# A change to a kernel

A Trainium2 kernel in raw Bass for eight cores. Each change is traced through the code before it is run; then its result is given, and at the end why.

## The inputs

From the reference program:

~~~python
kernel_name = 'mk_macaron_d2_jaxref_2048_c76ac6'
~~~

The reference program's inputs, by name, type and shape, before any split over the cores:

~~~text
L0_attn_x: float32 [8, 2048, 2048]
L0_attn_B: float32 [1024, 2048]
L0_attn_C: float32 [2048, 1024]
L0_attn_D: float32 [2048]
L0_ffn_w_gate_up: float32 [16384, 2048]
L0_ffn_w_down: float32 [2048, 8192]
L1_attn_W_in_x: float32 [512, 2048]
L1_attn_W_in_z: float32 [512, 2048]
L1_attn_conv_w: float32 [512, 1, 4]
L1_attn_conv_b: float32 [512]
L1_attn_W_param: float32 [1152, 512]
L1_attn_W_dt: float32 [32, 128]
L1_attn_b_dt: float32 [32]
L1_attn_A_log: float32 [32, 16]
L1_attn_D: float32 [512]
L1_attn_W_out: float32 [2048, 512]
L1_ffn_select_weight: float32 [8, 2048, 8]
L1_ffn_select_mean_diff: float32 [8, 2048]
L1_ffn_imp_center: float32 [8]
L1_ffn_imp_slope: float32 [8]
L1_ffn_lora_update: float32 [8, 2048, 8]
L1_ffn_lora_degen: float32 [8, 2048, 8]
L1_ffn_bias_w: float32 [8, 2048]
L1_ffn_debias_w: float32 [8, 2048]
~~~

## The kernel

This version passes the check below. Parts that the changes do not touch are left out, as marked.

~~~python
import numpy as np
import concourse.bass as bass
import concourse.mybir as mybir
from concourse.alu_op_type import AluOpType as OP
from concourse.bass_utils import run_bass_kernel_spmd
F32 = mybir.dt.float32
BF16 = mybir.dt.bfloat16
I32 = mybir.dt.int32
AF = mybir.ActivationFunctionType
AX = mybir.AxisListType.X
D = 2048
T = 2048
NK = 16
TC = 512
NW = 6
NW1 = 192
EPS = 1e-5
NC = 34
BYDVE = (0, 3, 6, 9, 12, 15)
BYPOOL = (1, 2, 4, 5, 7, 8, 10, 11, 13, 14)
class Ffn:
    def __init__(self, units, parts, first, c0=0, cn=TC, prev=None):
        self.units = units
        self.parts = parts
        self.nq = len(parts)
        self.first = first
        self.c0, self.cn = c0, cn
        self.prev = prev
        self.nslots = self.nq * 24
        self.n0 = self.m0 = self.g0 = 0
    def jp(self, q, r):
        if self.first:
            if q == 0 and r < 6:
                return r % 3, r // 3
            return 8 * q + r // 2, r % 2
        return 16 * self.parts[q] + r, 0
    def hcol(self, q, r):
        jp, tt = self.jp(q, r)
        return ((jp % 8) * 2 + tt if self.first else r) * TC
    def done2(self, jp):
        return self.n0 + (jp + 4 if jp < 3 else 2 * jp + 2)
    def m_of(self, q, d, tt):
        if self.first:
            return self.m0 + q * 32 + (d // 2) * 4 + tt * 2 + d % 2
        return self.m0 + q * 16 + d
    def before(self, q, d, tt):
        if q > 0:
            return self.m_of(q - 1, d, tt) + 1
        if self.prev is not None:
            return self.prev.m_of(self.prev.nq - 1, d, tt) + 1
        return 0
class Att:
    def __init__(self, unit, a):
        self.units = [unit]
        self.a = a
        self.nslots = 16
        self.g0 = 0
class Unit:
    def __init__(self, X, XB, L):
        self.X = X
        self.XB = XB
        self.L = L
class Task:
    def __init__(self, kind, start, n, **kw):
        self.kind = kind
        self.start = start
        self.n = n
        self.p = kw
class K:
    def __init__(self, nc, dram):
        self.nc = nc
        self.dr = dram
        self.t, self.v, self.s = nc.tensor, nc.vector, nc.scalar
        self.g, self.q = nc.gpsimd, nc.sync
        self.memory()
        self.semaphores()
        self.schedule()
    def memory(self):
        nc = self.nc
        A = nc.alloc_sbuf_tensor
        self.X = [A(f"X{i}", [128, NK * TC], F32) for i in range(3)]
        self.XB = [A(f"XB{i}", [128, NK * TC], BF16) for i in range(3)]
# ... lines 83 to 101 left out
        self.ps = [nc.alloc_psum_tensor(f"ps{i}", [128, 512], F32) for i in range(8)]
        C = self.CON
# ... lines 104 to 126 left out
        wb = ws.ap().bitcast(BF16)
        self.XC = ws[:, 0:2060].rearrange("p (b c) -> p b c", b=4)
        self.UA = ws[:, 2060:4108].rearrange("p (b c) -> p b c", b=4)
        self.XAB = wb[:, 8216:10264].rearrange("p (b c) -> p b c", b=4)
# ... lines 131 to 149 left out
    def semaphores(self):
        S = self.nc.alloc_semaphore
# ... lines 152 to 184 left out
        self.s_sp1, self.s_sp2, self.s_sp, self.s_d1 = S("sp1"), S("sp2"), S("sp"), S("d1")
        self.s_db, self.s_pb, self.s_pc, self.s_ab = S("db"), S("pb"), S("pc"), S("ab")
        self.s_b1, self.s_b2, self.s_sc, self.s_hc = S("b1"), S("b2"), S("sc"), S("hc")
        self.s_y1, self.s_y2, self.s_yb = S("y1"), S("y2"), S("yb")
        self.s_ao, self.s_aadd = S("ao"), S("aadd")
    def schedule(self):
        L = {n: i for i, n in enumerate(
            ["1.0", "1.1", "1.2", "2.0", "2.1", "3.0", "3.1", "2.2", "1.3", "2.3", "3.2", "3.3"])}
        P, Q, R = 0, 1, 2
# ... lines 194 to 214 left out
        def res(p, tt=0):
            return lambda d: (self.s_res, p.m_of(p.nq - 1, d, tt) + 1)
        def ares(p):
            return lambda d: (self.s_ares, 16 * p.a + d + 1)
        def load(i):
            return lambda d: (self.s_xl[i][d // 4], 16)
        def reload(i):
            return lambda d: (self.s_xr[i][d // 4], 16)
        def fadd(F):
            return lambda d: (self.s_fadd, 16 * F + d + 1)
        def aadd(U):
            return lambda d: (self.s_aadd, 16 * U + d + 1)
        def upd(p):
            return (self.s_up, p.n0 + p.nq * 16)
        T_ = []
        def stats(role, added, start, X, XB, ready, free, dps, **kw):
# ... lines 231 to 233 left out
            T_.append(Task("st", start, 16 // dps + (1 if added else 0), pe=1, role=role, X=X, XB=XB,
# ... lines 235 to 238 left out
                           S=self.nstat, guard=list(self.guard), **kw))
            p = T_[-1].p
            p["tail"] = kw.get("U") == 3 or kw.get("F") == 7
            p["xb0"] = 16 * p["kx"] - (8 if kw.get("F") == 7 else 0)
            p["sb"] = (0, 1) if kw.get("U") == 3 else (6, 7)
            if p["tail"]:
                p["beside"] = 4
            return p
        self.guard = []
        def ln(name, start, X, XB, ready, free, dps, dpn):
            p = stats("ln", name not in ("1.0", "1.1", "1.2"), start, X, XB, ready, free, dps,
                      L=L[name])
            T_.append(Task("lnn", start, 1 + 16 // dpn, pe=-1, L=L[name], X=X, XB=XB, dpn=dpn,
                           free=free, added=p["added"], k=p["k"], ks=p["ks"], S=p["S"],
                           sb=p["sb"], tail=False))
            self.guard = [(self.s_xn, 16 * L[name] + 16)]
        def ffn1(F, start, X, XB, ready, free, dps, added):
            p = stats("f", added, start, X, XB, ready, free, dps, F=F)
            T_.append(Task("f", 0, 7, pe=-1, F=F, X=X, XB=XB))
            if added:
                self.guard = [(self.s_fs, 4 * F + 4)]
        def layer1(u, start, X, XB, ready, free, dps, nxt):
            add = u < 3
            ffn1(2 * u, start, X, XB, ready, free, dps, add)
            p = stats("a", add, 0, X, XB, fadd(2 * u), [(self.s_ah, 4 * u + 2)], 4, U=u)
            T_.append(Task("an", 0, 1, pe=-1, added=add, k=p["k"], ks=p["ks"], S=p["S"],
                           sb=p["sb"], tail=p["tail"]))
            T_.append(Task("a", 0, 15, U=u, X=X, XB=XB, xb0=p["xb0"]))
            self.guard = [(self.s_zt, 4 * u + 4)]
            ffn1(2 * u + 1, 0, X, XB, aadd(u), [(self.s_zp, 4 * u + 4)], 4, add)
            T_.append(Task("out", 0, 1, F=2 * u + 1, X=X, u=u, nxt=nxt))
        pro = -14
        ln("1.0", pro, P, 0, load(P), [], 4, 4)
        ln("1.1", pro, Q, 1, load(Q), [], 4, 8)
        T_.append(Task("sel", 5, 4))
        ln("1.2", 16, R, 2, load(R), [(self.s_wst, 32)], 4, 4)
        ln("2.0", f2.g0, P, 0, res(f01, 0), [upd(f01)], 4, 4)
        ln("2.1", f2.g0, Q, 1, res(f01, 1), [upd(f01)], 4, 4)
        T_.append(Task("con", f2.g0 + 40, 8))
        ln("3.0", a0.g0 + 9, P, 0, ares(a0), [(self.s_st, 8)], 2, 2)
        ln("3.1", a1.g0 + 9, Q, 1, ares(a1), [(self.s_st, 16)], 2, 4)
        ln("2.2", g0.g0 + 10, R, 2, res(f2), [upd(f2)], 4, 4)
        T_.append(Task("spill", g0.g0 + 10, 1, L=L["2.2"]))
        layer1(0, g0.g0 + 89, P, 0, res(g0), [upd(g0)], 2, 3)
        ln("1.3", g1.g0 + 64, P, 0, reload(P), [(self.s_ah, 4)], 4, 4)
        layer1(1, g1.g0 + 89, Q, 1, res(g1), [upd(g1)], 2, 2)
        ln("2.3", f3.g0 + 89, P, 0, res(f3), [upd(f3)], 2, 2)
        ln("3.2", a2.g0 + 9, Q, 2, ares(a2), [(self.s_st, 24)], 2, 2)
        ln("3.3", a3.g0 + 11, P, 0, ares(a3), [(self.s_st, 32)], 2, 4)
        layer1(2, g2.g0 + 89, Q, 2, res(g2), [upd(g2)], 2, None)
        layer1(3, g3.g0 + 89, P, 0, res(g3), [upd(g3)], 2, None)
        self.lst_f = {x.p["F"]: 16 * x.p["k"] + 16 for x in T_
                      if x.kind == "st" and x.p["role"] == "f"}
        self.tasks = T_
        self.pro = pro
        self.unit_of_f3 = f3
    def background(self, of, pe=False):
        def begin(task):
            return of[task.kind](task) if task.kind in of else iter(())
        slot = self.pro
        early, done = None, 0
        for i, task in enumerate(self.tasks):
            while slot < task.start:
                yield
                slot += 1
            made = begin(task) if early is None else early
            steps = task.n + (task.p.get("pe", 0) if pe else 0)
            nxt = self.tasks[i + 1] if i + 1 < len(self.tasks) else task
            beside = nxt.p.get("beside", 0) if nxt is not task else 0
            first, early, done = done, None, 0
            for z in range(first, steps):
                next(made, None)
                if steps - z <= beside:
                    if early is None:
                        early = begin(nxt)
                    next(early, None)
                    done += 1
                yield
                slot += 1
            assert next(made, self) is self, task.kind
    def squares(self, p, d):
        if p["tail"]:
            return self.XB[1], d * TC
        return self.SQ, ((16 * p["k"] + d) % 4) * TC
    def copied(self, p, d):
        if p["role"] == "a" and p["tail"]:
            if d % 2:
                return self.s_xba, d // 2 + 1
            return self.s_xb, p["xb0"] + d // 2 + 1
        return self.s_xb, p["xb0"] + d + 1
    def xpb(self, U, b):
        return self.ps[(2, 3, 4, 5)[b] if U == 3 else 4 + b]
    def zpb(self, U, b):
        return self.ps[(6, 7, 2, 3)[b] if U == 3 else 4 + b]
    def fob(self, F, d):
        return 4 + (d % 3 if F >= 6 else d % 4)
    def w_pe(self):
        w = self.wpe
        self.wpe += 1
        slot = w % NW
        if w < NW1:
            self.t.wait_ge(self.s_w[slot], 16 * (w // NW + 1))
        else:
            self.t.wait_ge(self.s_wb[slot], 16 * ((w - NW1) // NW + 1))
        return self.WR[:, slot * 2048:(slot + 1) * 2048]
    def bank(self, b, sem, val):
        if self.bk[b] is not None:
            self.t.wait_ge(*self.bk[b])
        self.bk[b] = (sem, val)
        return self.ps[b]
    def pe(self):
        t = self.t
        self.wpe = 0
        self.wgu = {}
        self.bk = [None] * 8
        t.wait_ge(self.s_con, 5)
        t.transpose(self.ps[4][:, 0:16], self.TM[0:16, 0:128],
                    self.ID[0:16, 0:16]).then_inc(self.s_e16, 1)
        self.bk[4] = (self.s_m16, 1)
        bg = self.background({"st": self.pe_st, "f": self.pe_f, "a": self.pe_a,
                              "sel": self.pe_sel, "con": self.pe_con}, pe=True)
        for _ in range(-self.pro):
            next(bg)
        for p in self.passes:
            for s in range(p.nslots):
                if isinstance(p, Ffn):
                    q, r = divmod(s, 24)
                    if r < 16:
                        self.pe_up(p, q, r)
                    else:
                        self.pe_down(p, q, r - 16)
                elif s < 8:
                    self.pe_state(p, s)
                else:
                    self.pe_cout(p, s - 8)
                next(bg)
        for _ in bg:
            pass
    def pe_up(self, p, q, r):
        t = self.t
        jp, tt = p.jp(q, r)
        n = p.n0 + q * 16 + r
        u = p.units[tt]
        c0, cn = p.c0, p.cn
        XB = self.XB[u.XB]
        if tt == 0:
            self.wgu[jp] = [self.w_pe()]
        wg = self.wgu[jp][0]
        b = (n % 2) * 2
        ps = self.bank(b, self.s_silu, n + 1)
        for k in range(NK):
            if jp == 0:
                t.wait_ge(self.s_xn, 16 * u.L + k + 1)
            mm = t.matmul(ps[:, 0:cn], wg[:, k * 128:(k + 1) * 128],
                          XB[:, k * TC + c0:k * TC + c0 + cn], start=(k == 0), stop=(k == NK - 1))
        mm.then_inc(self.s_gate, 1)
        if tt == 0:
            self.wgu[jp].append(self.w_pe())
        wu = self.wgu[jp][1]
        ps = self.bank(b + 1, self.s_h, n + 1)
        for k in range(NK):
            mm = t.matmul(ps[:, 0:cn], wu[:, k * 128:(k + 1) * 128],
                          XB[:, k * TC + c0:k * TC + c0 + cn], start=(k == 0), stop=(k == NK - 1))
        mm.then_inc(self.s_up, 1)
    def pe_down(self, p, q, j):
        t = self.t
        H = self.H
        nh = p.n0 + (q + 1) * 16
        if p.first:
            w2 = self.w_pe()
            for i, (tt, dd) in enumerate(((0, 0), (0, 1), (1, 0), (1, 1))):
                d = 2 * j + dd
                m = p.m_of(q, d, tt)
                ps = self.bank(m % 4, self.s_res, m + 1)
                if j == 0 and i == 0:
                    t.wait_ge(self.s_h, nh - 1)
# ... lines 415 to 423 left out
        for dd in range(2):
# ... lines 425 to 427 left out
            if d == 0:
                t.wait_ge(self.s_h, nh - 1)
            ps = self.bank(m % 4, self.s_res, m + 1)
            for ib in range(16):
                if d == 0 and ib == 15:
# ... lines 433 to 436 left out
    def pe_state(self, p, nb):
        t = self.t
        u = p.units[0]
        XB = self.XB[u.XB]
        i = p.a * 8 + nb
        w = self.w_pe()
        ps = self.bank(nb % 4, self.s_tanh, i + 1)
        for k in range(NK):
            if nb == 0:
                t.wait_ge(self.s_xn, 16 * u.L + k + 1)
            mm = t.matmul(ps[:], w[:, k * 128:(k + 1) * 128],
                          XB[:, k * TC:(k + 1) * TC], start=(k == 0), stop=(k == NK - 1))
        mm.then_inc(self.s_st, 1)
    def pe_cout(self, p, j):
        t = self.t
        h0 = (p.a % 2) * 8 * TC
        w = self.w_pe()
        for dd in range(2):
            d = 2 * j + dd
            i = p.a * 16 + d
            ps = self.bank(d % 4, self.s_ares, i + 1)
            for nb in range(8):
                if d == 0:
                    t.wait_ge(self.s_tanh, p.a * 8 + nb + 1)
                mm = t.matmul(ps[:], w[:, dd * 1024 + nb * 128: dd * 1024 + (nb + 1) * 128],
                              self.H[:, h0 + nb * TC: h0 + (nb + 1) * TC],
                              start=(nb == 0), stop=(nb == 7))
            mm.then_inc(self.s_at, 1)
    def pe_st(self, task):
        t, p = self.t, task.p
        XB, k = self.XB[p["XB"]], p["k"]
        yield
        if p["role"] == "f":
            yield from self.pe_fst(p)
            return
        if p["added"]:
            for _ in range(16 // p["dps"]):
                yield
            b4 = self.bank(6, self.s_vt, p["S"] + 1)
            t.wait_ge(self.s_sx, 15 * p["ks"] + 15)
            t.matmul(b4[:], self.ONEF[:], self.MT[:], start=True, stop=True).then_inc(self.s_lq, 1)
            b5 = self.bank(7, self.s_vt, p["S"] + 1)
            t.wait_ge(self.s_pq, 15 * k + 15)
            t.matmul(b5[:], self.ONEF[:], self.VT[:], start=True, stop=True).then_inc(self.s_lq, 1)
            return
        b4 = self.bank(p["sb"][0], self.s_vt, p["S"] + 1)
        b5 = self.bank(p["sb"][1], self.s_vt, p["S"] + 1)
        if p["tail"]:
            xw = [self.w_pe(), self.w_pe()]
            xps = [self.bank(2 + b, self.s_xe, 13 + b) for b in range(2)]
        second = p["role"] == "ln" and p["L"] == 1
        if p["S"] == 0:
            t.wait_ge(self.s_con, 5)
        for d in range(16):
            i = 16 * k + d
            if second and d == 0:
                yield
                yield
                yield
            t.wait_ge(*self.copied(p, d))
            t.matmul(b4[:], self.ONES[:], XB[:, d * TC:(d + 1) * TC],
                     start=(d == 0), stop=(d == 15))
            t.wait_ge(self.s_sq, i + 1)
            sq, c = self.squares(p, d)
            t.matmul(b5[:], self.ONES[:], sq[:, c:c + TC],
                     start=(d == 0), stop=(d == 15)).then_inc(self.s_lst, 1)
            if p["tail"]:
                for b in range(2):
                    mm = t.matmul(xps[b][:], xw[b][:, d * 128:(d + 1) * 128],
                                  XB[:, d * TC:(d + 1) * TC], start=(d == 0), stop=(d == 15))
                    if d == 15:
                        mm.then_inc(self.s_xp, 1)
            if d % p["dps"] == p["dps"] - 1 and d < 15 and not second:
                yield
    def pe_fst(self, p):
        t = self.t
        XB, F, k, dps = self.XB[p["XB"]], p["F"], p["k"], p["dps"]
        bs = [self.bank(4, self.s_fc, NC * F + 8), self.bank(5, self.s_fc, NC * F + 8)]
        grp = 4 if p["tail"] else 8
        for d in range(16):
            if not p["added"]:
                i = 16 * k + d
                t.wait_ge(self.s_sq, i + 1)
                sq, c0 = self.squares(p, d)
                for g in range(4):
                    c = c0 + g * 128
                    mm = t.matmul(bs[g // 2][:, 280 + g % 2:281 + g % 2], sq[:, c:c + 128],
                                  self.ONES[:, 0:1], start=(d == 0 and g % 2 == 0), stop=False)
                mm.then_inc(self.s_lst, 1)
            if d % grp == grp - 1:
                if d // grp % (8 // grp) == 0:
                    w = self.w_pe()
                for b in range(d - grp + 1, d + 1):
                    kk = b % 8
                    t.wait_ge(*self.copied(p, b))
                    for g in range(4):
                        c = b * TC + g * 128
                        mm = t.matmul(bs[g // 2][:, (g % 2) * 137:(g % 2) * 137 + 137],
                                      XB[:, c:c + 128], w[:, kk * 137:(kk + 1) * 137],
                                      start=(b == 0 and g % 2 == 0 and p["added"]),
                                      stop=(b == 15 and g % 2 == 1 and not p["added"]))
                if d % 8 == 7:
                    mm.then_inc(self.s_ah, 1)
            if d % dps == dps - 1 and d < 15:
                yield
        if p["added"]:
            yield
            t.wait_ge(self.s_pq, 15 * k + 15)
            for g in range(4):
                t.matmul(bs[g // 2][:, 280 + g % 2:281 + g % 2], self.VT[:, g * 128:(g + 1) * 128],
                         self.ONEF[:, 0:1], start=False, stop=(g % 2 == 1)).then_inc(self.s_fs, 1)
    def pe_sel(self, task):
        t = self.t
        t.wait_ge(self.s_sel, 48)
        b6 = self.bank(6, self.s_cc, 8)
        for k in range(NK):
            mm = t.matmul(b6[:, 0:136], self.ONEF[:], self.WF[:, k], start=(k == 0),
                          stop=(k == NK - 1))
        mm.then_inc(self.s_cw, 1)
        yield
        b7 = self.bank(7, self.s_cc, 3)
        for k in range(NK):
            mm = t.matmul(b7[:, 0:16], self.WF[:, k, 0:128], self.MDF[:, k], start=(k == 0),
                          stop=(k == NK - 1))
        mm.then_inc(self.s_cw, 1)
        t.wait_ge(self.s_cq, 1)
        for k in range(NK):
            mm = t.matmul(b6[:, 140:148], self.ONEF[:], self.SQM[:, k], start=(k == 0),
                          stop=(k == NK - 1))
        mm.then_inc(self.s_cw, 1)
        t.matmul(b6[:, 148:164], self.ONEF[0:1, :], self.CSR, start=True,
                 stop=True).then_inc(self.s_cw, 1)
        yield
        yield
        b7 = self.bank(7, self.s_cc, 9)
        t.wait_ge(self.s_cc, 5)
        t.matmul(b7[:, 0:128], self.ONEF[:], self.DG, start=True, stop=True).then_inc(self.s_cw, 1)
    def pe_con(self, task):
        t = self.t
        b6 = self.bank(6, self.s_nw1, 1)
        for b in range(8):
            w = self.w_pe()
            for k in range(NK):
                mm = t.matmul(b6[:, b:b + 1], w[:, k * 128:(k + 1) * 128], self.ONES[:, 0:1],
                              start=(k == 0), stop=(k == NK - 1))
            mm.then_inc(self.s_w1, 1)
            if b < 7:
                yield
    def pe_f(self, task):
        t, p = self.t, task.p
        F = p["F"]
        yield
        b7 = self.bank(7, *((self.s_cbs, F + 1) if F < 6 else (self.s_fadd, 16 * F + 16)))
        t.wait_ge(self.s_fc, NC * F + 27)
        t.matmul(b7[:], self.ONEF[:], self.CD, start=True, stop=True).then_inc(self.s_cb, 1)
        b6 = self.bank(6, self.s_mz, F + 1)
        t.wait_ge(self.s_fc, NC * F + NC)
        for i in range(4):
            mm = t.matmul(b6[:, i * 128:(i + 1) * 128], self.FX[:, i * 128:(i + 1) * 128],
                          self.ID[:], start=True, stop=True)
        mm.then_inc(self.s_ex, 1)
        for e in range(4):
            yield
            w = self.w_pe()
            t.wait_ge(self.s_mz, F + 1)
            for dd in range(4):
                d = e * 4 + dd
                i = 16 * F + d
                ps = self.bank(self.fob(F, d), self.s_fadd, i + 1)
                t.matmul(ps[:], w[:, dd * 128:(dd + 1) * 128], self.MMX,
                         start=True, stop=True).then_inc(self.s_fo, 1)
    def pe_a(self, task):
        t, p = self.t, task.p
        U, XB = p["U"], self.XB[p["XB"]]
        for b in range(4):
            if U == 3 and b < 2:
                if b:
                    yield
                continue
            w = self.w_pe()
            ps = self.bank(4 + b if U < 3 else 2 + b, self.s_xe, 4 * U + b + 1)
            for k in range(NK):
                if b == 0:
                    t.wait_ge(self.s_xb, p["xb0"] + k + 1)
                mm = t.matmul(ps[:], w[:, k * 128:(k + 1) * 128], XB[:, k * TC:(k + 1) * TC],
                              start=(k == 0), stop=(k == NK - 1))
            mm.then_inc(self.s_xp, 1)
            if b % 2:
                yield
        for b in range(4):
            w = self.w_pe()
            ps = self.bank(4 + b if U < 3 else (6, 7, 2, 3)[b], self.s_ze, 4 * U + b + 1)
            for k in range(NK):
                mm = t.matmul(ps[:], w[:, k * 128:(k + 1) * 128], XB[:, k * TC:(k + 1) * TC],
                              start=(k == 0), stop=(k == NK - 1))
            mm.then_inc(self.s_zp, 1)
            if b % 2:
                yield
        yield
        w = self.w_pe()
        ps = self.bank(4 if U < 3 else 0, self.s_dtc, U + 1)
        for kc in range(4):
            t.wait_ge(self.s_xab, 4 * U + kc + 1)
            mm = t.matmul(ps[:], w[:, kc * 128:(kc + 1) * 128], self.XAB[:, kc],
                          start=(kc == 0), stop=(kc == 3))
        mm.then_inc(self.s_dtp, 1)
        yield
        t.wait_ge(self.s_dtc, U + 1)
        ps = self.bank(5 if U < 3 else 1, self.s_d1, U + 1)
        t.matmul(ps[0:32, :], self.WDT[:], self.DTF, start=True, stop=True).then_inc(self.s_dt, 1)
        yield
        for b in range(4):
            i = 4 * U + b
            w = self.w_pe()
            ps = self.bank(4 + (3 * b + 1) % 4, self.s_b1, i + 1)
            for kc in range(4):
                mm = t.matmul(ps[:], w[:, kc * 128:(kc + 1) * 128], self.XAB[:, kc],
                              start=(kc == 0), stop=(kc == 3))
            mm.then_inc(self.s_pb, 1)
            ps = self.bank(4 + (3 * b + 2) % 4, self.s_y1, i + 1)
            for kc in range(4):
                mm = t.matmul(ps[:], w[:, 512 + kc * 128: 512 + (kc + 1) * 128],
                              self.XAB[:, kc], start=(kc == 0), stop=(kc == 3))
            mm.then_inc(self.s_pc, 1)
            ps = self.bank(4 + (3 * b) % 4, self.s_b2, i + 1)
            t.wait_ge(self.s_d1, U + 1)
            t.matmul(ps[:], self.EHN[:, b * 128:(b + 1) * 128], self.DL,
                     start=True, stop=True).then_inc(self.s_db, 1)
            yield
        for e in range(4):
            w = self.w_pe()
            if U == 3 and e == 0:
                pss = [self.bank(d, self.s_aadd, 16 * U + d + 1) for d in range(4)]
                for kc in range(4):
                    t.wait_ge(self.s_yb, 4 * U + kc + 1)
                    for d in range(4):
                        mm = t.matmul(pss[d][:], w[:, d * 512 + kc * 128: d * 512 + (kc + 1) * 128],
                                      self.YB[:, kc], start=(kc == 0), stop=(kc == 3))
                        if kc == 3:
                            mm.then_inc(self.s_ao, 1)
                yield
                continue
            for dd in range(4):
                d = 4 * e + dd
                i = 16 * U + d
                ps = self.bank((4 if U < 3 else 0) + d % 4, self.s_aadd, i + 1)
                for kc in range(4):
                    if d == 0:
                        t.wait_ge(self.s_yb, 4 * U + kc + 1)
                    mm = t.matmul(ps[:], w[:, dd * 512 + kc * 128: dd * 512 + (kc + 1) * 128],
                                  self.YB[:, kc], start=(kc == 0), stop=(kc == 3))
                mm.then_inc(self.s_ao, 1)
            if e < 3:
                yield
    def act(self):
        s = self.s
        s.wait_ge(self.s_con, 5)
        bg = self.background({"st": self.act_st, "lnn": self.act_lnn, "an": self.act_lnn,
                              "f": self.act_f, "a": self.act_a, "sel": self.act_sel})
        for _ in range(-self.pro):
            next(bg)
        for p in self.passes:
            for sl in range(p.nslots):
                if isinstance(p, Ffn):
                    q, r = divmod(sl, 24)
                    if r < 16:
                        self.act_silu(p.n0 + q * 16 + r, p.cn)
                elif sl < 8:
                    self.act_tanh(p, sl)
                next(bg)
        for _ in bg:
            pass
    def act_silu(self, n, cn):
        s = self.s
        s.wait_ge(self.s_gate, n + 1)
        if n >= 2:
            s.wait_ge(self.s_h, n - 1)
        s.activation(self.TG[:, (n % 2) * TC:(n % 2) * TC + cn], self.ps[(n % 2) * 2][:, 0:cn],
                     AF.Silu).then_inc(self.s_silu, 1)
    def act_tanh(self, p, nb):
        s = self.s
        h0 = (p.a % 2) * 8 * TC
        s.wait_ge(self.s_st, p.a * 8 + nb + 1)
        s.activation(self.H[:, h0 + nb * TC: h0 + (nb + 1) * TC], self.ps[nb % 4][:],
                     AF.Tanh).then_inc(self.s_tanh, 1)
    def act_st(self, task):
        s, p = self.s, task.p
        X, k = self.X[p["X"]], p["k"]
        if p["tail"]:
            s.wait_ge(self.s_ah, 8)
            s.wait_ge(self.s_lst, 16 * k)
# ... lines 728 to 736 left out
        for d in range(16):
# ... lines 738 to 746 left out
            else:
                if i >= 4 and not p["tail"]:
                    s.wait_ge(self.s_lst, i - 3)
                sq, c = self.squares(p, d)
                s.activation(sq[:, c:c + TC], X[:, d * TC:(d + 1) * TC],
                             AF.Square).then_inc(self.s_sq, 1)
                if p["role"] == "a" and p["tail"] and d % 2:
                    s.activation(self.XB[p["XB"]][:, d * TC:(d + 1) * TC],
                                 X[:, d * TC:(d + 1) * TC], AF.Copy).then_inc(self.s_xba, 1)
            if d % p["dps"] == p["dps"] - 1 and d < 15:
                yield
    def act_lnn(self, task):
        s, i = self.s, task.p["S"]
        if task.p["tail"]:
            self.act_table(AF.Ln)
        s.wait_ge(self.s_vt, i + 1)
        s.activation(self.VT[:], self.VT[:], AF.Ln, bias=self.EPSC).then_inc(self.s_ln, 1)
        s.wait_ge(self.s_ln, i + 1)
        s.activation(self.VT[:], self.VT[:], AF.Exp, scale=-0.5).then_inc(self.s_r, 1)
        yield
    def act_table(self, func):
        self.s.activation(self.DUM, self.ONEF[:, 0:1], func)
    def act_sel(self, task):
        s, dr = self.s, self.dr
        s.wait_ge(self.s_sel, 48)
        s.activation(self.SQM, self.MDF[:, :, 0:8], AF.Square).then_inc(self.s_cq, 1)
        yield
        yield
        s.wait_ge(self.s_cc, 2)
        for h in range(2):
            s.dma_start(out=dr["selupd_b"][h],
                        in_=self.WC[:, h * 1096:(h + 1) * 1096]).then_inc(self.s_wst, 16)
        yield
    def act_f(self, task):
        s, F = self.s, task.p["F"]
        if F >= 6:
            self.act_table(AF.Ln)
        s.wait_ge(self.s_fc, NC * F + 5)
        s.activation(self.R4, self.V4, AF.Ln, bias=self.EPSC).then_inc(self.s_fl, 1)
        s.wait_ge(self.s_fl, F + 1)
        s.activation(self.R4, self.R4, AF.Exp, scale=-0.5).then_inc(self.s_fr, 1)
        if F >= 6:
            self.act_table(AF.Sigmoid)
        s.wait_ge(self.s_fc, NC * F + 18)
        s.activation(self.G, self.Z, AF.Sigmoid).then_inc(self.s_g, 1)
        yield
        yield
        s.wait_ge(self.s_cb, F + 1)
        s.activation(self.CB, self.ps[7][:], AF.Copy).then_inc(self.s_cbs, 1)
        s.wait_ge(self.s_ex, F + 1)
        s.activation(self.MMX, self.ps[6][:], AF.Copy).then_inc(self.s_mz, 1)
    def act_a(self, task):
        s, U = self.s, task.p["U"]
        if U == 0:
            s.wait_ge(self.s_par, 16 * 6)
            s.activation(self.ACOL, self.ALOG, AF.Exp).then_inc(self.s_ac0, 1)
            s.wait_ge(self.s_ac0, 1)
            s.mul(self.ACOL, self.ACOL, -1.0).then_inc(self.s_ac, 1)
        yield
        yield
        self.act_u(U, 0)
        yield
        yield
        self.act_u(U, 1)
        yield
        s.wait_ge(self.s_dtp, U + 1)
        s.activation(self.DTF, self.ps[4 if U < 3 else 0][:], AF.Copy).then_inc(self.s_dtc, 1)
        yield
        SP = self.SP
        if U == 3:
            self.act_table(AF.Exp)
        s.wait_ge(self.s_dt, U + 1)
        s.activation(SP, self.ps[5 if U < 3 else 1][0:32, :], AF.Abs,
                     bias=self.BDT).then_inc(self.s_sp1, 1)
        s.wait_ge(self.s_sp1, U + 1)
        s.activation(SP, SP, AF.Exp, scale=-1.0).then_inc(self.s_sp2, 1)
        s.wait_ge(self.s_sp2, U + 1)
        s.activation(SP, SP, AF.Ln, bias=self.ONEF[0:32, 0:1]).then_inc(self.s_sp, 1)
        for b in range(4):
            yield
            i = 4 * U + b
            s.wait_ge(self.s_db, i + 1)
            if b >= 2:
                s.wait_ge(self.s_sc, i - 1)
            if b == 0 and U == 0:
                s.wait_ge(self.s_ac, 1)
            s.activation(self.XC[:, b % 2, 0:512], self.ps[4 + (3 * b) % 4][:], AF.Exp,
                         scale=self.ACOL[:, b:b + 1]).then_inc(self.s_ab, 1)
            if b == 0:
                for z in range(4):
                    s.wait_ge(self.s_zt, 4 * U + z + 1)
                    s.activation(self.ZS[:, z], self.ZT[z], AF.Silu).then_inc(self.s_z, 1)
    def act_u(self, U, e):
        s = self.s
        for b in (2 * e, 2 * e + 1):
            s.wait_ge(self.s_cvv, 16 * U + 8 * e + 7 + b % 2)
            s.activation(self.XAB[:, b], self.UA[:, b], AF.Silu,
                         bias=self.CVB[:, b:b + 1]).then_inc(self.s_xab, 1)
        for b in (2 * e, 2 * e + 1):
            s.activation(self.UA[:, b], self.UA[:, b], AF.Silu,
                         bias=self.CVB[:, b:b + 1]).then_inc(self.s_ua, 1)
    def dve(self):
        v = self.v
        v.wait_ge(self.s_e16, 1)
        v.tensor_copy(self.M16[:], self.ps[4][:, 0:16]).then_inc(self.s_m16, 1)
        bg = self.background({"st": self.dve_st, "lnn": self.dve_lnn, "an": self.dve_an,
                              "f": self.dve_f, "a": self.dve_a, "sel": self.dve_sel,
                              "con": self.dve_con})
        for _ in range(-self.pro):
            next(bg)
        for p in self.passes:
            for sl in range(p.nslots):
                if isinstance(p, Ffn):
                    q, r = divmod(sl, 24)
                    if r < 16:
                        self.dve_h(p, q, r)
                    else:
                        self.dve_res(p, q, r - 16)
                elif sl < 8:
                    self.dve_dx(p, sl)
                else:
                    self.dve_ares(p, sl - 8)
                next(bg)
        for _ in bg:
            pass
    def dve_h(self, p, q, r):
        v = self.v
        n = p.n0 + q * 16 + r
        v.wait_ge(self.s_silu, n + 1)
        v.wait_ge(self.s_up, n + 1)
        c = p.hcol(q, r)
        cn = p.cn
        v.tensor_tensor(self.H[:, c:c + cn], self.TG[:, (n % 2) * TC:(n % 2) * TC + cn],
                        self.ps[(n % 2) * 2 + 1][:, 0:cn], OP.mult).then_inc(self.s_h, 1)
    def dve_res(self, p, q, j):
        v = self.v
        for tt in range(len(p.units)):
            for dd in range(2):
                d = 2 * j + dd
                m = p.m_of(q, d, tt)
                c = d * TC + p.c0
                x = self.X[p.units[tt].X][:, c:c + p.cn]
                v.wait_ge(self.s_dn, m + 1)
                if p.before(q, d, tt):
                    v.wait_ge(self.s_res, p.before(q, d, tt))
                v.scalar_tensor_tensor(x, self.ps[m % 4][:, 0:p.cn], 0.5, x, OP.mult,
                                       OP.add).then_inc(self.s_res, 1)
    def dve_dx(self, p, nb):
        v = self.v
        u = p.units[0]
        X, XB = self.X[u.X], self.XB[u.XB]
        v.wait_ge(self.s_par, 16 * 6)
        for d in (2 * nb, 2 * nb + 1):
            v.wait_ge(self.s_xn, 16 * u.L + d + 1)
            x = X[:, d * TC:(d + 1) * TC]
            if p.a == 2:
                v.wait_ge(self.s_xr[1][d // 4], 16)
            v.scalar_tensor_tensor(x, XB[:, d * TC:(d + 1) * TC], self.DC0[:, d:d + 1], x,
                                   OP.mult, OP.add).then_inc(self.s_dx, 1)
    def dve_ares(self, p, j):
        v = self.v
        X = self.X[p.units[0].X]
        for d in (2 * j, 2 * j + 1):
            i = p.a * 16 + d
            x = X[:, d * TC:(d + 1) * TC]
            v.wait_ge(self.s_dx, i + 1)
            v.wait_ge(self.s_at, i + 1)
            v.tensor_tensor(x, self.ps[d % 4][:], x, OP.add).then_inc(self.s_ares, 1)
    def dve_st(self, task):
        v, p = self.v, task.p
        X, XB, k = self.X[p["X"]], self.XB[p["XB"]], p["ks"]
        MT = self.MT[:]
# ... lines 919 to 926 left out
        for d in range(16):
            v.wait_ge(*p["ready"](d))
            x = X[:, d * TC:(d + 1) * TC]
            if copy and not (p["role"] == "a" and p["tail"] and d % 2):
                v.tensor_copy(XB[:, d * TC:(d + 1) * TC], x).then_inc(self.s_xb, 1)
            if add and d == 1:
# ... lines 933 to 938 left out
    def dve_mv(self, p):
        v, i = self.v, p["S"]
        MT, VT = self.MT[:], self.VT[:]
# ... lines 942 to 952 left out
    def dve_an(self, task):
        self.dve_mv(task.p)
        self.v.wait_ge(self.s_r, task.p["S"] + 1)
        yield
    def dve_lnn(self, task):
        v, p = self.v, task.p
        L, X, XB = p["L"], self.X[p["X"]], self.XB[p["XB"]]
# ... lines 960 to 974 left out
    def dve_sub(self, L, X, d):
        if d > 1:
            self.v.wait_ge(self.s_xn, 16 * L + d - 1)
        self.v.tensor_tensor(self.TM[:, (d % 2) * TC:(d % 2 + 1) * TC], X[:, d * TC:(d + 1) * TC],
                             self.MT[:], OP.subtract).then_inc(self.s_tmp, 1)
    def dve_sel(self, task):
# ... lines 981 to 984 left out
        WC = self.WC.rearrange("p (k c) -> p k c", k=16)
# ... lines 986 to 1005 left out
    def dve_con(self, task):
        v = self.v
        for _ in range(7):
            yield
        v.wait_ge(self.s_w1, 8)
        v.tensor_single_scalar(self.NW1, self.ps[6][:, 0:8], -1.0, OP.mult).then_inc(self.s_nw1, 1)
    def dve_f(self, task):
        v, p = self.v, task.p
        F, X = p["F"], self.X[p["X"]]
# ... lines 1015 to 1025 left out
        def four(a):
            return a.unsqueeze(2)
# ... lines 1028 to 1038 left out
        FX = self.FX.rearrange("p (g c) -> p g c", g=4)
        v.memset(FX[:, :, 8:64], 0.0).then_inc(c, 1)
        def per(a):
            return a.rearrange("p (g n) -> p g n", n=8)
        def each(a):
            return a.unsqueeze(1).to_broadcast([128, 4, 8])
        def wide(a):
            return a.unsqueeze(2).to_broadcast([128, 4, 8])
# ... lines 1047 to 1060 left out
        SQN = self.SQN.rearrange("p (g c) -> p g c", g=4)
# ... lines 1062 to 1131 left out
    def dve_xe(self, U, b):
        v = self.v
        x = self.XC[:, b, 3:515]
        v.wait_ge(self.s_xp, 4 * U + b + 1)
        v.scalar_tensor_tensor(x, self.MT[:], self.NW1[:, b:b + 1], self.xpb(U, b)[:], OP.mult,
                               OP.add).then_inc(self.s_xe, 1)
        v.wait_ge(self.s_xe, 4 * U + b + 1)
        v.tensor_tensor(x, x, self.VT[:], OP.mult).then_inc(self.s_xc, 1)
    def dve_ze(self, U, b):
        v = self.v
        z = self.ZT[b]
        v.wait_ge(self.s_zp, 4 * U + b + 1)
        v.scalar_tensor_tensor(z, self.MT[:], self.NW1[:, 4 + b:5 + b], self.zpb(U, b)[:], OP.mult,
                               OP.add).then_inc(self.s_ze, 1)
        v.wait_ge(self.s_ze, 4 * U + b + 1)
        v.tensor_tensor(z, z, self.VT[:], OP.mult).then_inc(self.s_zt, 1)
    def dve_conv(self, U, e):
        v, XC, UA = self.v, self.XC, self.UA
        k0 = 16 * U + 8 * e
        for b in (2 * e, 2 * e + 1):
            v.wait_ge(self.s_xc, 4 * U + b + 1)
            v.tensor_scalar(UA[:, b], XC[:, b, 3:515], self.CVW[:, b * 4 + 3: b * 4 + 4],
                            None, OP.mult).then_inc(self.s_cvv, 1)
        for k in (2, 1, 0):
            for b in (2 * e, 2 * e + 1):
                v.wait_ge(self.s_cvv, k0 + 2 * (2 - k) + b % 2 + 1)
                v.scalar_tensor_tensor(UA[:, b], XC[:, b, k:k + 512],
                                       self.CVW[:, b * 4 + k: b * 4 + k + 1], UA[:, b],
                                       OP.mult, OP.add).then_inc(self.s_cvv, 1)
    def dve_a(self, task):
        v, p = self.v, task.p
        U, X = p["U"], self.X[p["X"]]
        XC, UA = self.XC, self.UA
        HALO = self.HALO[:].rearrange("p (b c) -> p b c", b=4)
        if U > 0:
            v.wait_ge(self.s_hs, U)
        if U == 0:
            v.wait_ge(self.s_nw1, 1)
            v.wait_ge(self.s_par, 16 * 6)
        v.tensor_copy(XC[:, :, 0:3], HALO).then_inc(self.s_halo, 1)
        self.dve_xe(U, 0)
        self.dve_xe(U, 1)
        yield
        v.wait_ge(self.s_halo, U + 1)
        self.dve_conv(U, 0)
        yield
        self.dve_xe(U, 2)
        self.dve_xe(U, 3)
        yield
        self.dve_conv(U, 1)
        v.tensor_copy(HALO, XC[:, :, 512:515]).then_inc(self.s_hs, 1)
        yield
        self.dve_ze(U, 0)
        self.dve_ze(U, 1)
        yield
        self.dve_ze(U, 2)
        if U < 3:
            self.dve_ze(U, 3)
        yield
        v.wait_ge(self.s_sp1, U + 1)
        v.tensor_scalar(self.DL, self.ps[5 if U < 3 else 1][0:32, :], self.BDT, 0.0, OP.add,
                        OP.max).then_inc(self.s_d0, 1)
        v.wait_ge(self.s_d0, U + 1)
        v.wait_ge(self.s_sp, U + 1)
        v.tensor_tensor(self.DL, self.DL, self.SP, OP.add).then_inc(self.s_d1, 1)
        if U == 3:
            self.dve_ze(U, 3)
        yield
        BU, HS = XC[:, 2, 0:512], XC[:, 3, 0:512]
        for b in range(4):
            i = 4 * U + b
            db, pb, pc = (self.ps[4 + (3 * b + z) % 4] for z in range(3))
            v.wait_ge(self.s_hs, U + 1)
            v.wait_ge(self.s_pb, i + 1)
            v.wait_ge(self.s_ua, i + 1)
            if b > 0:
                v.wait_ge(self.s_yb, i)
            v.tensor_tensor(BU, pb[:], UA[:, b], OP.mult).then_inc(self.s_b1, 1)
            v.wait_ge(self.s_b1, i + 1)
            v.wait_ge(self.s_ab, i + 1)
            v.tensor_tensor(BU, db[:], BU, OP.mult).then_inc(self.s_b2, 1)
            v.wait_ge(self.s_b2, i + 1)
            if U > 0:
                v.wait_ge(self.s_hc, i - 3)
            v.tensor_tensor_scan(HS, XC[:, b % 2, 0:512], BU,
                                 0.0 if U == 0 else self.HC[:, b:b + 1],
                                 OP.mult, OP.add).then_inc(self.s_sc, 1)
            v.wait_ge(self.s_sc, i + 1)
            if U < 3:
                v.tensor_copy(self.HC[:, b:b + 1], HS[:, 511:512]).then_inc(self.s_hc, 1)
            v.wait_ge(self.s_pc, i + 1)
            v.tensor_tensor(BU, pc[:], HS, OP.mult).then_inc(self.s_y1, 1)
            v.wait_ge(self.s_y1, i + 1)
            v.scalar_tensor_tensor(BU, UA[:, b], self.DCOL[:, b:b + 1], BU, OP.mult,
                                   OP.add).then_inc(self.s_y2, 1)
            v.wait_ge(self.s_y2, i + 1)
            v.wait_ge(self.s_z, 4 * U + 4)
            v.tensor_tensor(self.YB[:, b], BU, self.ZS[:, b], OP.mult).then_inc(self.s_yb, 1)
            yield
        for d in range(16):
            i = 16 * U + d
            x = X[:, d * TC:(d + 1) * TC]
            v.wait_ge(self.s_ao, i + 1)
            v.tensor_tensor(x, self.ps[(4 if U < 3 else 0) + d % 4][:], x,
                            OP.add).then_inc(self.s_aadd, 1)
            if d % 4 == 3 and d < 15:
                yield
    def pool(self):
        g, dr = self.g, self.dr
        it = self.VT.ap().bitcast(I32)
        it2 = self.MT.ap().bitcast(I32)
        g.memset(self.ONES[:], 1.0).then_inc(self.s_c0b, 1)
        g.memset(self.ONEF[:], 1.0).then_inc(self.s_c0b, 1)
        g.memset(self.RST[:], 1.0).then_inc(self.s_c0b, 1)
        g.memset(self.EPSC, EPS).then_inc(self.s_c0b, 1)
        g.memset(self.HALO[:], 0.0).then_inc(self.s_c0b, 1)
        g.iota(it[0:32, 0:512], [[0, 1], [0, 1], [-1, 32], [0, 16]],
               base=0, channel_multiplier=1).then_inc(self.s_c0b, 1)
        g.iota(it2[:, 0:128], [[-1, 128]], base=0, channel_multiplier=1).then_inc(self.s_c0b, 1)
        g.iota(it2[0:16, 128:256], [[0, 1], [0, 1], [-1, 16], [0, 8]],
               base=0, channel_multiplier=1).then_inc(self.s_c0b, 1)
        g.wait_ge(self.s_c0b, 8)
        g.memset(self.RST[:].rearrange("p (a b) -> p a b", b=8)[:, :, 0:1],
                 0.0).then_inc(self.s_con, 1)
        g.tensor_single_scalar(self.EHN[:], it[0:32, 0:512], 0.0,
                               OP.is_equal).then_inc(self.s_con, 1)
        g.tensor_single_scalar(self.ID[:], it2[:, 0:128], 0.0,
                               OP.is_equal).then_inc(self.s_con, 1)
        g.tensor_single_scalar(self.TM[0:16, 0:128], it2[0:16, 128:256], 0.0,
                               OP.is_equal).then_inc(self.s_con, 1)
        g.wait_ge(self.s_con, 4)
        g.memset(self.HC[:], 0.0).then_inc(self.s_con, 1)
        g.dma_start(out=self.WDT[:], in_=dr["wdt"]).then_inc(self.s_parc, 16)
# ... lines 1265 to 1291 left out
    def w_pool(self, w, src, rel):
        g = self.g
        slot = w % NW
        for sem, val in self.rel[slot]:
            g.wait_ge(sem, val)
        dst = self.WR[:, slot * 2048:(slot + 1) * 2048]
        if len(src.shape) == 3:
            dst = dst.rearrange("p (a b) -> p a b", a=src.shape[1])
        g.dma_start(out=dst, in_=src).then_inc(self.s_w[slot], 16)
        self.rel[slot] = [rel, (self.s_ws[slot], 16 * (w // NW + 1))]
# ... lines 1302 to 1318 left out
    NCAST = 8 * 3 + 12 + 1
    def pool_st(self, task):
        g, p = self.g, task.p
        k = p["k"]
        VT = self.VT[:]
# ... lines 1324 to 1337 left out
    def pool_f(self, task):
        g, p = self.g, task.p
        F, X = p["F"], self.X[p["X"]]
        yield
        yield
        for e in range(4):
            yield
            for d in range(4 * e, 4 * e + 4):
                if d in BYPOOL:
                    x = X[:, d * TC:(d + 1) * TC]
                    g.wait_ge(self.s_cbs, F + 1)
                    g.tensor_tensor(x, x, self.CB, OP.mult).then_inc(self.s_tp, 1)
    def pool_out(self, task):
        g, p, dr = self.g, task.p, self.dr
        F, i, u = p["F"], p["X"], p["u"]
        X = self.X[i]
# ... lines 1354 to 1373 left out
    def pool_spill(self, task):
        g, dr, L = self.g, self.dr, task.p["L"]
        g.wait_ge(self.s_xn, 16 * L + 16)
        for c in range(4):
            g.dma_start(out=dr["x2s"][:, c * 2048:(c + 1) * 2048],
                        in_=self.X[2][:, c * 2048:(c + 1) * 2048]).then_inc(self.s_spill[c], 16)
        for c in range(4):
            g.wait_ge(self.s_spill[c], 16)
        yield
# ... lines 1383 to 1461 left out
    def sp_landed(self):
        w = self.wsp
        self.wsp += 1
        slot = w % NW
        self.q.wait_ge(self.s_w[slot], 16 * (w // NW + 1))
        return self.WR[:, slot * 2048:(slot + 1) * 2048], slot
    def sp_stored(self, w1):
        if w1 > self.w1max:
            self.q.wait_ge(self.s_ws[w1 % NW], 16 * (w1 // NW + 1))
            self.w1max = w1
    w1max = -1
    def w_sp(self, src, cols, rel):
        q = self.q
        slot = self.wsp % NW
        self.wsp += 1
        for sem, val in self.rel[slot]:
            q.wait_ge(sem, val)
        q.dma_start(out=self.WR[:, slot * 2048: slot * 2048 + cols],
                    in_=src).then_inc(self.s_wb[slot], 16)
        self.rel[slot] = [rel]
    def sp_con(self, task):
        self.q.wait_ge(self.s_cast, 16 * self.NCAST)
        for b in range(8):
            self.w_sp(self.dr["wxz_b"][b], 2048, (self.s_w1, b + 1))
            if b < 7:
                yield
    def sp_st(self, task):
        p = task.p
        if p["role"] == "a" and p["tail"]:
            yield
            for b in range(2):
# ... lines 1493 to 1496 left out
        for d in range(16):
            if d % 8 == (3 if p["tail"] else 7):
                if p["F"] == 0 and d == 7:
                    self.q.wait_ge(self.s_wst, 32)
# ... lines 1501 to 1504 left out
    def sp_f(self, task):
        dr, F = self.dr, task.p["F"]
        yield
        for e in range(4):
            yield
            self.w_sp(dr["dgnb_b"][e], 512, (self.s_fo, 16 * F + 4 * e + 4))
    def sp_a(self, task):
        dr, U = self.dr, task.p["U"]
# ... lines 1513 to 1532 left out
    def build(self):
        self.s_c0b = self.nc.alloc_semaphore("c0b")
        self.pe()
        self.act()
        self.dve()
        self.pool()
        self.sp()
def build_fused():
    nc = bass.Bass("TRN2", target_bir_lowering=False)
    DT = nc.dram_tensor
# ... lines 1543 to 1561 left out
def _host_weight_maps(inputs):
    def a(name):
        return np.asarray(inputs[name])
    def c(x):
        return np.ascontiguousarray(x)
# ... lines 1567 to 1575 left out
    mu = a("L1_ffn_select_mean_diff").T.reshape(16, 128, 8)
    db = a("L1_ffn_debias_w").T.reshape(16, 128, 8)
    selmu = c(np.concatenate([selw, updw, mu], axis=2).transpose(1, 0, 2)).reshape(128, 2176)
    mudb = c(np.concatenate([mu, db], axis=2).transpose(1, 0, 2)).reshape(128, 256)
    dgn = a("L1_ffn_lora_degen").transpose(0, 2, 1).reshape(64, 2048)
    bias = a("L1_ffn_bias_w")
# ... lines 1582 to 1605 left out
_PROG = {}
def kernel(**inputs):
    wmap = _host_weight_maps(inputs)
    x = np.asarray(inputs["L0_attn_x"])
    if "nc" not in _PROG:
        _PROG["nc"] = build_fused()
    in_maps = [dict(wmap, res_in=np.ascontiguousarray(x[b].T)) for b in range(8)]
    out = run_bass_kernel_spmd(_PROG["nc"], in_maps, core_ids=list(range(8)))
    return np.stack([out.results[b]["res_out"].T for b in range(8)]).astype(np.float32)
~~~

## The check

Each version is built for the chip and then run in the instruction-level simulator with its race detector on. The run must end, and the outputs must be finite and agree with the reference within bounds. A version can fail by a data race, a semaphore race, a deadlock, NaN or inf, wrong values, a read of memory that it has not written, or a refusal by the build. The simulator fills memory that was never written with NaN and refuses most reads of bytes that still belong to an earlier tile.

## Change 1, to the kernel above

~~~diff
--- before.py
+++ after.py
@@ -330,6 +330,8 @@
         return self.ps[(2, 3, 4, 5)[b] if U == 3 else 4 + b]
     def zpb(self, U, b):
         return self.ps[(6, 7, 2, 3)[b] if U == 3 else 4 + b]
+    def lpb(self, U, i):
+        return 4 + i % 4 if U < 3 else (4, 5, 6, 7, 2, 3)[i % 6]
     def fob(self, F, d):
         return 4 + (d % 3 if F >= 6 else d % 4)
     def w_pe(self):
@@ -500,10 +502,11 @@
             sq, c = self.squares(p, d)
             t.matmul(b5[:], self.ONES[:], sq[:, c:c + TC],
                      start=(d == 0), stop=(d == 15)).then_inc(self.s_lst, 1)
-            if p["tail"]:
+            if p["tail"] and d % 4 == 3:
                 for b in range(2):
-                    mm = t.matmul(xps[b][:], xw[b][:, d * 128:(d + 1) * 128],
-                                  XB[:, d * TC:(d + 1) * TC], start=(d == 0), stop=(d == 15))
+                    for k in range(d - 3, d + 1):
+                        mm = t.matmul(xps[b][:], xw[b][:, k * 128:(k + 1) * 128],
+                                      XB[:, k * TC:(k + 1) * TC], start=(k == 0), stop=(k == 15))
                     if d == 15:
                         mm.then_inc(self.s_xp, 1)
             if d % p["dps"] == p["dps"] - 1 and d < 15 and not second:
@@ -648,17 +651,17 @@
         for b in range(4):
             i = 4 * U + b
             w = self.w_pe()
-            ps = self.bank(4 + (3 * b + 1) % 4, self.s_b1, i + 1)
+            ps = self.bank(self.lpb(U, 3 * b + 1), self.s_b1, i + 1)
             for kc in range(4):
                 mm = t.matmul(ps[:], w[:, kc * 128:(kc + 1) * 128], self.XAB[:, kc],
                               start=(kc == 0), stop=(kc == 3))
             mm.then_inc(self.s_pb, 1)
-            ps = self.bank(4 + (3 * b + 2) % 4, self.s_y1, i + 1)
+            ps = self.bank(self.lpb(U, 3 * b + 2), self.s_y1, i + 1)
             for kc in range(4):
                 mm = t.matmul(ps[:], w[:, 512 + kc * 128: 512 + (kc + 1) * 128],
                               self.XAB[:, kc], start=(kc == 0), stop=(kc == 3))
             mm.then_inc(self.s_pc, 1)
-            ps = self.bank(4 + (3 * b) % 4, self.s_b2, i + 1)
+            ps = self.bank(self.lpb(U, 3 * b), self.s_b2, i + 1)
             t.wait_ge(self.s_d1, U + 1)
             t.matmul(ps[:], self.EHN[:, b * 128:(b + 1) * 128], self.DL,
                      start=True, stop=True).then_inc(self.s_db, 1)
@@ -830,12 +833,14 @@
                 s.wait_ge(self.s_sc, i - 1)
             if b == 0 and U == 0:
                 s.wait_ge(self.s_ac, 1)
-            s.activation(self.XC[:, b % 2, 0:512], self.ps[4 + (3 * b) % 4][:], AF.Exp,
+            s.activation(self.XC[:, b % 2, 0:512], self.ps[self.lpb(U, 3 * b)][:], AF.Exp,
                          scale=self.ACOL[:, b:b + 1]).then_inc(self.s_ab, 1)
             if b == 0:
                 for z in range(4):
                     s.wait_ge(self.s_zt, 4 * U + z + 1)
                     s.activation(self.ZS[:, z], self.ZT[z], AF.Silu).then_inc(self.s_z, 1)
+                if U == 3:
+                    self.act_table(AF.Exp)
     def act_u(self, U, e):
         s = self.s
         for b in (2 * e, 2 * e + 1):
@@ -1200,7 +1205,7 @@
         BU, HS = XC[:, 2, 0:512], XC[:, 3, 0:512]
         for b in range(4):
             i = 4 * U + b
-            db, pb, pc = (self.ps[4 + (3 * b + z) % 4] for z in range(3))
+            db, pb, pc = (self.ps[self.lpb(U, 3 * b + z)] for z in range(3))
             v.wait_ge(self.s_hs, U + 1)
             v.wait_ge(self.s_pb, i + 1)
             v.wait_ge(self.s_ua, i + 1)
~~~

### Trace

1. The hunks, in order.
   - New `lpb(U, i)`: banks `4 + i % 4` for U < 3, and `(4, 5, 6, 7, 2, 3)[i % 6]` for U = 3.
   - `pe_st`: the tail's x-projection matmuls into `xps[0]`, `xps[1]` (banks 2, 3) are issued in groups of four chunks when `d % 4 == 3`, with a new inner loop `for k in range(d - 3, d + 1)`. It touches XB, `xw`, `s_xp`, and the Python name `k`.
   - `pe_a`: the banks of pb, pc and db come from `lpb`; semaphores `s_b1`, `s_y1`, `s_b2` stay.
   - `act_a`: the Exp read of db uses `lpb`; for U = 3 an `act_table(AF.Exp)` is added after the four ZS Silus, writing `DUM`.
   - `dve_a`: db, pb and pc are read through `lpb`.

2. `lpb` for U < 3. `4 + i % 4` with i = 3b + z equals the old `4 + (3 * b + z) % 4`, so units 0 to 2 keep their banks on all three engines.

3. `lpb` for U = 3. With z = 0, 1, 2 for db, pb, pc: b = 0 gives 4, 5, 6; b = 1 gives 7, 2, 3; b = 2 gives 4, 5, 6; b = 3 gives 7, 2, 3. PE, ACT and DVE use the same index, so writer and readers agree.

4. Do the new banks 2 and 3 still hold z projections when pb and pc of b = 1 arrive? `zpb(3, 2)` is bank 2 and `zpb(3, 3)` is bank 3, entered as `self.bank(..., self.s_ze, 4 * U + b + 1)`, so `bk[2] = (s_ze, 15)` and `bk[3] = (s_ze, 16)`. The next `self.bank(2, ...)` and `self.bank(3, ...)` wait for those. `dve_ze` increments `s_ze` on the instruction that reads the bank. The DVE issues `dve_ze(U, 3)` before the b loop, so there is no cycle here.

5. Reuse inside the loop. Bank 4 for b = 2 waits `s_b2 >= 13`. The DVE's `s_b2` instruction waits `s_ab >= i + 1`, so both ACT's Exp read and the DVE's own read of db are past. Banks 5 and 6 wait `s_b1` and `s_y1`, incremented by their only readers. The e = 0 output group takes banks 0 to 3: 2 waits `s_b1 >= 16`, 3 waits `s_y1 >= 16`, 0 waits `s_dtc`, 1 waits `s_d1`. Those reads all precede the final `s_yb` that this group needs anyway, so the bank move closes.

6. The added `act_table(AF.Exp)` writes only `DUM`, which the printed lines touch nowhere except in `act_table` on the ACT queue. The operands are legal SBUF ones and `ONEF` is a constant. It increments nothing, so no semaphore count moves.

7. The grouped projection, trip by trip. At d = 3 the loop runs k = 0 to 3 for b = 0 and then b = 1; at d = 15, k = 12 to 15. `start` is set at k = 0 and `stop` at k = 15, so each of banks 2 and 3 gets 16 accumulating matmuls. Chunks d-3 to d of XB were all waited for by `t.wait_ge(*self.copied(p, d))` at those d. `mm` at d = 15 is the k = 15 matmul, so `s_xp` counts as before. The sums themselves are right.

8. Does the inner name `k` disturb anything else? The generator opens with `XB, k = self.XB[p["XB"]], p["k"]`, and the outer loop computes `i = 16 * k + d` on every trip, then `t.wait_ge(self.s_sq, i + 1)`. The new loop assigns that same `k`. After d = 3 it holds 3, after d = 7 it holds 7, after d = 11 it holds 11.

9. Which value should it hold? The assignment of `p["k"]` is left out. Only non-added tasks increment `s_lst` in `pe_st` and `pe_fst`, 16 each: "1.0", "1.1", "1.2", F = 6, the U = 3 "a" task and F = 7. `act_st` waits `self.s_lst, 16 * k` in a tail task, a value that must be reachable in the passing code. Before the U = 3 task, four tasks have supplied 64, so `p["k"]` is 4 by this count. The right waits are `s_sq >= 65` to `s_sq >= 80`.

10. The waits now issued for U = 3.
    - d = 0 to 3: k = 4, `s_sq >= 65, 66, 67, 68`, correct.
    - d = 4 to 7: k = 3, `s_sq >= 53, 54, 55, 56`. These are already met, since d = 3 needed 68.
    - d = 8: k = 7, i = 120, `s_sq >= 121`.

    `squares` is computed from `p["k"]` and d, and for a tail is `self.XB[1], d * TC`, so the address read stays right while the wait does not.

11. Does another wait order the d = 4 read after ACT's square? ACT writes `sq[:, c:c + TC]`, XB[1] columns 2048 to 2559, with `s_sq`. PE's remaining wait at d = 4 is `copied`: even d, so `s_xb`, incremented by the DVE's copy of chunk 4. That says nothing of ACT's square. PE's last word from ACT is `s_xba >= 2`, attached to the copy of chunk 3, which precedes square 4 on ACT's queue. At d = 5, `s_xba >= 3` comes after squares 4 and 5 on a queue that the Trainium skill's ScalarE and PSUM pages call strict FIFO, but PE has by then already issued the read of square 4. The read at d = 4 is unordered with its writer; d = 6 repeats it.

12. Is the same task also stuck? At d = 8 PE waits `s_sq >= 121`. Six non-added tasks of 16 squares give 96 in all, and F = 7's 16 come after PE has finished this task. At most 80 can arrive, so PE would stop there for ever.

13. Other users of this code: "1.0" to "1.2" have `tail` False and never enter the inner loop; F = 7 leaves through `pe_fst`. The fault is confined to the U = 3 task, which every run executes.

14. Weighing. The bank rotation and the table load close. The reused name `k` gives two faults in one task: an unordered PE read of XB[1] against ACT's Square at d = 4, then an unreachable wait at d = 8. Both exist on every schedule, and the read comes four chunks before the stop. A detector that judges ordering should name the data race first; if the ACT square lands early and only overlap is judged, the hang would be the report. The forecast is a data race, with deadlock the near alternative.

Verdict before the run: it fails with a data race (chance of passing: 2 in 100).

### Result

The version failed with a data race.

~~~text
RaceCondition: Single-core race (core 0)
READ(XB1) without proper synchronization with prior op WRITE(XB1) which is Activation instruction #1035, but this READ is only synchronized with Activation instructions through #1034.
Prior Instruction I-35072 : ACT Activation out=[dt.bfloat16@XB1_set+2048:[[8192, 128], [1, 512]]] in=[dt.float32@X0_set+2048:[[8192, 128], [1, 512]], 0, 1, 0] func=ActivationFunctionType.Square  update:S[sq]++1
Current Instruction I-31573 :  PE Matmult out=[dt.float32@ps1_set:[[512, 128], [1, 512]]] in=[dt.bfloat16@XB1_set+2048:[[8192, 128], [1, 512]], dt.bfloat16@ONES_set:[[128, 128], [1, 128]]] start_tensor_calc=False stop_tensor_calc=False tile_size=(128, 128) tile_position=(0, 0)  update:S[lst]++1
~~~

## Trying a fix

Steps 8 to 11 found it: the new inner `k` leaves 3, so chunk 4 waits `s_sq >= 53` instead of 69. The message's READ of `XB1_set+2048` into `ps1` is that chunk; ACT #1035 is its Square and #1034 the copy of chunk 3. The loop needs its own name.

~~~diff
--- before.py
+++ after.py
@@ -505,7 +505,7 @@
             if p["tail"] and d % 4 == 3:
                 for b in range(2):
-                    for k in range(d - 3, d + 1):
-                        mm = t.matmul(xps[b][:], xw[b][:, k * 128:(k + 1) * 128],
-                                      XB[:, k * TC:(k + 1) * TC], start=(k == 0), stop=(k == 15))
+                    for kk in range(d - 3, d + 1):
+                        mm = t.matmul(xps[b][:], xw[b][:, kk * 128:(kk + 1) * 128],
+                                      XB[:, kk * TC:(kk + 1) * TC], start=(kk == 0), stop=(kk == 15))
                     if d == 15:
                         mm.then_inc(self.s_xp, 1)
~~~

With `kk`, `k` stays 4 and the waits run from `s_sq >= 65` to 80, which closes the race and also the unreachable 121 of step 12. The grouped matmuls keep their order, flags and final `s_xp` increment. No count or space moves. The rotation of banks 4 to 7, 2, 3 closes against its `self.bank` waits, also for F = 7, which takes bank 4 after `s_b2 >= 15`. The left-out weight releases are the small remaining risk. Chance of passing: 95 in 100.

The patched version passed the check.

The run confirms that renaming the variable removes the race, and it reached no hang; the patched version was not run on a chip. The patch cures the fault, adds no order beyond that of the kernel before the change and gives up no part of the change. The bank rotation and the added table load passed only together with the rest. "`k` stays 4" in the forecast takes over the count of step 9, which rests partly on left-out lines, as does the 69 in the cause. The printed lines show no other place to mend.

## Why change 1 failed

The rule is that of the Trainium skill's overview of the architecture: the engines run in parallel and synchronize only through semaphores, so a read on one needs a wait that covers the write on another. Before the change nothing in `pe_st` rebound `k`, and `t.wait_ge(self.s_sq, i + 1)` gave every chunk its own target. A chip would be exposed too: PE could read XB1 before ACT writes it (not run).

The trace in hindsight. Steps 8, 10 and 11 decided it and hold, down to the ordering through the copy of chunk 3. For the strict FIFO queue that step 11 relies on, the page to cite is the one on PSUM. The failing run settles step 14's doubt over which report comes first: the race. The hang of step 12 was never reported by itself; the same rename removes its wait, and the patched version ran to its end. The totals of step 12, like the value 4 in step 9, rest partly on left-out lines of `act_st` and `stats`. The race needs only that the value exceeds 3, since with 3 the wait at d = 4 would have been the right one; the message, which finds that read uncovered, agrees.

To carry over. When a change adds an inner loop to a generator whose outer loop computes semaphore targets, check that the new loop variable does not rebind a name those targets use; recompute the first wait after the inner loop has run.
